# A change to a kernel

A Trainium2 kernel in raw Bass. Each change is traced through the code before it is run; then its result is given, and at the end why.

## The inputs

The reference program's inputs, by name, type and shape:

~~~text
L0_attn_x: float32 [8, 512, 128]
L0_attn_w_qkv: float32 [128, 384]
L0_attn_w_out: float32 [128, 128]
L0_ffn_router_w: float32 [7, 128]
L0_ffn_w_gate: float32 [7, 128, 512]
L0_ffn_w_up: float32 [7, 128, 512]
L0_ffn_w_down: float32 [7, 512, 128]
L0_ffn_sw_gate: float32 [1, 128, 512]
L0_ffn_sw_up: float32 [1, 128, 512]
L0_ffn_sw_down: float32 [1, 512, 128]
L1_attn_W_qkv: float32 [384, 128]
L1_attn_W_out: float32 [128, 128]
L1_ffn_gate_W: float32 [128, 8]
L1_ffn_gate_b: float32 [8]
L1_ffn_W1: float32 [8, 128, 256]
L1_ffn_b1: float32 [8, 256]
L1_ffn_W2: float32 [8, 256, 128]
L1_ffn_b2: float32 [8, 128]
L1_ffn_ln_gamma: float32 [128]
L1_ffn_ln_beta: float32 [128]
~~~

## The kernel

This version passes the check below. Parts that the changes do not touch are left out, as marked.

~~~python
from contextlib import ExitStack
import concourse.bass as bass
from concourse import mybir
F32 = mybir.dt.float32
BF16 = mybir.dt.bfloat16
U32 = mybir.dt.uint32
I32 = mybir.dt.int32
ALU = mybir.AluOpType
ACT = mybir.ActivationFunctionType
AX = mybir.AxisListType
P = 128
D = 128
S = 512
B = 8
NT = S // P
H = 16
DH = D // H
HG = 4
NG = H // HG
DIL = 4
# ... lines 21 to 26 stand in the diff
KC = 10
EPS = 1e-5
def attention(nc, X, const, w, scratch, causal, due=None):
    L = "c" if causal else "w"
    KINDS = 1 if causal else 3
    U = 8 if causal else 12
    R = U // HG
    SMU = HG * NT
    MROWS = KINDS * HG * SPLIT
    CUT = 2 if causal else 4
    AHEAD = SMU * (U - CUT) // U
    NE = 2 * HG
    VC = 0 if causal else KC
    with nc.cleanup_on_exit(), ExitStack() as ctx:
        def sb(name, shape, dt=F32):
            return ctx.enter_context(nc.sbuf_tensor(L + name, shape, dt))
        def sem(name):
            return nc.alloc_semaphore(name=L + name)
        QS = sb("qs", [P, H, S], BF16)
        KS = sb("ks", [P, H, S], BF16)
        ML = sb("ml", [SPLIT, 2, 2 * HG, S], BF16)
        E = sb("e", [P, NE, 2 * S])
        V = sb("v", [P, NT, H, 2 * VC + VW])
        VP = V if causal else sb("vp", [P, DIL, H, VW])
        VS = sb("vs", [P, 2, NT, D])
# ... lines 52 to 55 left out
        xnT = sb("xnT", [P, S])
        QK = sb("qk", [P, 2, S])
        QR = sb("qr", [P, 2, S])
        PT = sb("pt", [P, 2, SPLIT, S], BF16)
        TQ = sb("tq", [P, 2, S])
        M = sb("m", [P, HG, NT, NT * DIL])
        MD = sb("md", [P, HG, NT, NT * DIL])
        NM = sb("nm", [P, KINDS * HG, NT])
        NR = sb("nr", [P, KINDS * HG, NT])
        MT = sb("mt", [P, NT, MROWS], BF16)
        MR = sb("mr", [MROWS, S], BF16)
        OS = sb("os", [P, 2, S])
        JUNK = sb("junk", [P, 4, S], BF16) if causal else None
        RL = sb("rl", [P, NT, KINDS * HG, 1])
        PR = sb("pr", [P, NT, KINDS * HG, DH])
        ON = sb("on", [P, NT, D])
        OT = sb("ot", [P, S])
        ST = ctx.enter_context(nc.psum_tensor(L + "st", [P, 2, 2 * S], F32))
# ... lines 74 to 80 stand in the diff
        s_pow = sem("pow")
        s_pj = sem("pj")
        s_vs = sem("vs")
        s_rope = sem("rope")
        s_xt = sem("xt")
# ... lines 86 to 89 left out
        s_vc = sem("vc")
        s_sm = sem("sm")
        s_mx = sem("mx")
# ... lines 93 to 99 stand in the diff
        s_tri = sem("tri")
        s_pv = sem("pv")
        s_ev = sem("ev")
        s_no = sem("no")
# ... lines 104 to 110 stand in the diff
        if due:
            s_yg = [sem(f"yg{i}") for i in range(2)]
        sdram, mdram = scratch
        SLOTS = B * NG
        def slot(n):
# ... lines 116 to 118 left out
            early = [round(i * AHEAD / (U - CUT)) for i in range(U - CUT + 1)]
            at = {}
            def put(i, name, which, *args):
                if 0 <= which < (B if name in SEQ else SLOTS):
                    at.setdefault(i, []).append((name, which, *args))
            put(1, "pv", n - 1, R - 1)
            put(5, "pv", n, 0)
            if causal:
                put(2, "evac", n - 1)
                put(3, "sel", n - 1)
                put(CUT - 1, "maxima", n + 1)
                put(CUT + 1, "rows", n + 1)
                if g == 0:
                    if b == 0:
                        put(0, "norm_stats", 1)
# ... lines 134 to 172 left out
            else:
# ... lines 174 to 191 left out
                if g == 1:
                    put(0, "proj", b + 1, 1)
                    put(0, "parts_out", b + 1, 0)
                    put(1, "part1", b + 1, 1)
                    put(2, "left1", b + 1, 1)
                    put(8, "part2", b + 1, 1)
                    put(8, "left2", b + 1, 1)
                    put(7, "parts_out", b + 1, 1)
                    put(half, "vcopy", b, 3)
                if g == 2:
                    put(0, "stacks", b + 1, 0)
                    put(0, "stacks", b + 1, 1)
                    put(1, "values", b + 1, 0)
                    put(9, "values", b + 1, 1)
                if g == 3:
                    put(0, "stacks", b + 1, 2)
                    put(0, "vcopy", b + 1, 0)
                    put(0, "vcopy", b + 1, 1)
            ev = at.get(-1, [])
            for i in range(U):
                ev.append(("scores", n, i))
                if i < CUT and n + 1 < SLOTS:
                    ev += [("smax", n + 1, AHEAD + j) for j in range(late[i], late[i + 1])]
                if i >= CUT and n + 2 < SLOTS:
# ... lines 216 to 225 stand in the diff
                order += [("rot", 0, side), ("join", 0, side)]
            order += [("part1", 0, side), ("left1", 0, side), ("part2", 0, side), ("left2", 0, side), ("parts_out", 0, side)]
        order += [("stacks", 0, 0), ("stacks", 0, 1), ("stacks", 0, 2), ("values", 0, 0)]
        if not causal:
            order.append(("values", 0, 1))
        order += [("vcopy", 0, 0), ("vcopy", 0, 1)]
        if due:
            order.append(("early", 1))
        order += [("smax", 0, j) for j in range(SMU)]
        order += [("maxima", 0), ("rows", 0)]
        order += [("smax", 1, j) for j in range(AHEAD)]
        order.append(("ready", 0))
        for n in range(SLOTS):
# ... lines 239 to 244 stand in the diff
                "xT": lambda: (s_xt, n + 1),
                "proj": lambda: (s_rope, 4 * n + 2 * more[0] + 1) if causal else (s_pj, 2 * n + more[0] + 1),
                "rot": lambda: (s_rope, 4 * n + 2 * more[0] + 2),
                "values": lambda: (s_vs, NV * n + more[0] + 1),
                "rows": lambda: (s_mr, n + 1),
                "sel": lambda: (s_no, NNO * n + 2),
                "heads_T": lambda: (s_ot, n + 1),
                "out_proj": lambda: (s_res, n + 1),
            }[name]()
        def walk(eng, handlers):
            turn = -1
            for e in order:
# ... lines 257 to 265 stand in the diff
        def window(x, t):
            n = P // DIL
            return x.rearrange("p (f i) -> p f i", f=DIL)[:, :, t * n:(t + 1) * n]
# ... lines 269 to 275 left out
        def _(pe):
            def xT(b, turn):
                pe.wait_ge(s_ln, 2 * b + 2)
                for t in range(NT):
                    m = pe.transpose(MI[:, t * P:(t + 1) * P], xn[:, t, :], const["ident"])
# ... lines 281 to 295 stand in the diff
                if j == 0:
                    pe.wait_ge(s_rd[g], 32 * b + 32)
                if n or j >= 2:
                    pe.wait_ge(s_mx, SMU * n + j - 1)
                keys = (t + 1) * P if causal else S
                pe.matmul(SM[:, j % 2, 0:keys], QS[0:MR0, h, t * P:(t + 1) * P], KS[0:MR0, h, 0:keys], start=True,
                          stop=True, skip_group_check=True).then_inc(s_sm, 1)
            def rows(n, g, b, turn):
                pe.wait_ge(s_ms, 4 * n + 4)
                out = MI[0:MROWS, 0:S // 2].bitcast(BF16)
                for t in range(NT):
                    m = pe.transpose(out[:, t * P:(t + 1) * P], MT[:, t, :], const["ident_b"])
                m.then_inc(s_full, 1)
            def scores(n, g, b, turn, i):
# ... lines 310 to 312 left out
                if i == 0:
                    pe.wait_ge(s_ml, 16 * MRD * (n + 1))
                if n or i >= 2:
                    pe.wait_ge(s_ex, U * n + i - 1)
# ... lines 317 to 323 stand in the diff
                        at = kind * S
                        pe.matmul(st[:, at:at + S], const["ones_b"][0:SPLIT, :], ML[:, g % 2, kind * HG + hs, :],
                                  start=True, stop=False, skip_group_check=True)
                        for t in range(NT):
                            q, k, out = QS[0:MR0, h, :], KS[0:MR0, h, :], st[:, at:at + S]
                            if kind == 0:
                                q, k, out = window(q, t), k[:, t * P:(t + 1) * P], window(out, t)
                            else:
                                q, k, out = q[:, t * P:(t + 1) * P], k[:, t::DIL], out[:, t * P:(t + 1) * P]
                            m = pe.matmul(out, k, q, start=False, stop=(t == NT - 1), skip_group_check=True)
# ... lines 334 to 340 stand in the diff
                pe.wait_ge(s_tri if causal else s_ex, U * n + HG * (r + 1))
                if r == 0:
                    pe.wait_ge(s_vc, n + 1)
                    if n:
                        pe.wait_ge(s_ev, n)
                if not causal and r == 0:
                    for kind in range(2):
                        for t in range(NT):
                            for hs in range(HG):
                                out = OA[VW * hs:VW * (hs + 1), :]
                                e = E[:, e_slot(g, hs), kind * S:(kind + 1) * S]
                                if kind == 0:
                                    out, e = window(out, t), window(e, t)
                                    val = V[:, t, g * HG + hs, 2 * VC:2 * VC + VW]
                                else:
                                    out, e = out[:, t * P:(t + 1) * P], e[:, t * P:(t + 1) * P]
                                    val = VP[:, t, g * HG + hs, :]
                                m = pe.matmul(out, val, e, start=(kind == 0 and t == 0), stop=False,
                                              skip_group_check=True)
                else:
                    blocks = cols(r) if causal else [(2 * (r - 1) + c, c * S, S) for c in range(2)]
                    for kb, at, width in blocks:
                        for hs in range(HG):
                            m = pe.matmul(OA[VW * hs:VW * (hs + 1), S - width:S], V[:, kb, g * HG + hs, 0:VW],
                                          E[:, e_slot(g, HG * r + hs), at:at + width],
                                          start=(causal and kb == 0), stop=(kb == NT - 1), skip_group_check=True)
                m.then_inc(s_pv, 1)
            def sel(n, g, b, turn):
                pe.wait_ge(s_ev, n + 1)
                c = KINDS * HG * OC
                for t in range(NT):
                    m = pe.matmul(MI[:, c * t:c * (t + 1)], OS[:, g % 2, t * P:(t + 1) * P], const["pick"][:, 0:c],
                                  start=True, stop=True, skip_group_check=True)
                m.then_inc(s_full, 1)
            def heads_T(b, turn):
                pe.wait_ge(s_no, NNO * NG * (b + 1))
                for t in range(NT):
                    m = pe.transpose(MI[:, t * P:(t + 1) * P], ON[:, t, :], const["ident"])
                m.then_inc(s_full, 1)
            def out_proj(b, turn):
                pe.wait_ge(s_ot, b + 1)
                for t in range(NT):
                    m = pe.matmul(MI[:, t * P:(t + 1) * P], OT[:, t * P:(t + 1) * P], w["out"], start=True, stop=True)
                m.then_inc(s_full, 1)
            walk(pe, dict(xT=xT, proj=proj, rot=rot, values=values, smax=smax, rows=rows, scores=scores, pv=pv,
                          sel=sel, heads_T=heads_T, out_proj=out_proj))
        @block.scalar
        def _(act):
# ... lines 389 to 397 stand in the diff
                act.activation(out, got, ACT.Copy).then_inc(done, 1)
            def to_phases(out, got):
                return out.rearrange("p (f i) -> p f i", f=DIL), got.rearrange("p (i f) -> p f i", f=DIL)
            def from_phases(out, got):
                return out.rearrange("p (i f) -> p f i", f=DIL), got.rearrange("p (f i) -> p f i", f=DIL)
            def proj(b, turn, side):
                if causal:
# ... lines 405 to 411 stand in the diff
                else:
                    act.wait_ge(s_pj, 2 * b + side + 1)
                if b:
                    act.wait_ge(s_pw[side], 16 * SPLIT * SPLIT * b)
                act.activation(PT[:, side, 0, :], QK[:, side, :], ACT.Copy).then_inc(s_pa[side], 1)
            def part2(b, turn, side):
                act.wait_ge(s_pt[side], NPT * b + NPT - 1)
                act.activation(PT[:, side, 1, :], QR[:, side, :], ACT.Copy).then_inc(s_pa[side], 1)
# ... lines 420 to 426 stand in the diff
                if U * n + i >= NE:
                    act.wait_ge(s_pv, R * n + r - 1)
                width = (sum(c[2] for c in cols(r)) if causal else 2 * S)
                act.activation(E[:, e_slot(g, i), 0:width], ST[:, (U * g + i) % 2, 0:width], ACT.Exp, scale=SCALE
                               ).then_inc(s_ex, 1)
            def evac(n, g, b, turn):
                act.wait_ge(s_pv, R * n + R)
                if n >= 2:
# ... lines 435 to 441 stand in the diff
            def norm_stats(b, turn):
                if due:
                    dve.wait_ge(s_yg[b % 2], 16 * 2 * NT * (b // 2 + 1))
# ... lines 445 to 450 left out
            def norm_rows(b, turn):
                dve.wait_ge(s_pow, 2 * b + 2)
                if b:
                    dve.wait_ge(s_xt, b)
                for t in range(NT):
                    m = dve.tensor_scalar(xn[:, t, :], X[:, b * NT + t, :], mv[:, t, 0:1], rstd[:, t:t + 1],
                                          ALU.subtract, ALU.mult)
                m.then_inc(s_ln, 1)
            def rotate(b, turn, side, second):
                dve.wait_ge(s_full, turn + 1)
                out = TQ[:, 0, :] if not second else TQ[:, 1, :]
                if side:
# ... lines 463 to 469 stand in the diff
                    rotate(b, turn, side, 0)
            def rot(b, turn, side):
                rotate(b, turn, side, 1)
# ... lines 473 to 479 stand in the diff
                    if SMU * n + j >= 4:
                        dve.wait_ge(s_mx, SMU * n + j - 3)
                    dve.tensor_tensor_reduce(JUNK[:, j % 4, 0:keys], SM[:, j % 2, 0:keys], const["mask_wide"][:, S - keys:S], 1.0,
# ... lines 483 to 487 left out
            def maxima(n, g, b, turn):
                dve.wait_ge(s_mx, SMU * (n + 1))
                if causal:
# ... lines 491 to 500 left out
                own = bass.AP(M, 0, [[HG * NT * step, P], [NT * step, HG], [step + 1, DIL], [DIL, NT]])
                dve.tensor_reduce(NM[:, 2 * HG:3 * HG, :], own, AX.X, ALU.max, negate=True).then_inc(s_mp, 1)
# ... lines 503 to 506 left out
                dve.wait_ge(s_mp, 4 * n + 4)
                maxima_parts(n)
# ... lines 509 to 515 stand in the diff
                        dve.tensor_copy(part[:, i], last[:, :, :]).then_inc(s_ms, 1)
                        dve.wait_ge(s_ms, 4 * n + 2 * i + 1)
                    to = NR[:, :, :] if i == 0 else part[:, SPLIT - 1]
                    if i < SPLIT - 1:
                        dve.tensor_tensor(to, last[:, :, :], part[:, i], ALU.subtract).then_inc(s_ms, 1)
                    if i == 0:
                        dve.wait_ge(s_ms, 4 * n + 2)
# ... lines 523 to 529 stand in the diff
                k = KINDS * HG
                got = MI[:, 0:NT * k * OC].rearrange("p (t k c) -> p t k c", t=NT, k=k)
                dve.reciprocal(RL[:, :, :, :], got[:, :, :, DH:OC]).then_inc(s_no, 1)
                dve.wait_ge(s_no, NNO * n + 1)
                if b:
                    dve.wait_ge(s_ot, b)
                out = ON[:, :, g * HG * DH:(g + 1) * HG * DH]
                to = out.rearrange("p t (h c) -> p t h c", h=HG) if causal else PR[:, :, :, :]
                dve.tensor_tensor(to, got[:, :, :, 0:DH], RL[:, :, :, :].broadcast_to([P, NT, k, DH]), ALU.mult
                                  ).then_inc(s_no, 1)
                if causal:
                    return
                dve.wait_ge(s_no, NNO * n + 2)
                dve.tensor_reduce(out, PR[:, :, :, :].rearrange("p t (k h) c -> p t (h c) k", k=KINDS), AX.X,
                                  ALU.add).then_inc(s_no, 1)
            def out_proj(b, turn):
# ... lines 546 to 553 stand in the diff
            def results(b, turn, t, j):
                if j:
                    pool.wait_ge(s_yg[b % 2], 16 * 2 * NT * (b // 2) + 16 * (NT + t))
                gather(b, t, j)
            def gather(b, t, j):
                at = bass.IndirectOffsetOnAxis(ap=due[0][:, j, b * NT + t:b * NT + t + 1], axis=0)
                pool.indirect_dma_start(X[:, b * NT + t, :], None, due[1], at, compute_op=ALU.add
                                        ).then_inc(s_yg[b % 2], 16)
            def early(b, turn):
# ... lines 563 to 567 left out
            if due:
                early(0, None)
            def norm_rows(b, turn):
                pool.wait_ge(s_ln, 2 * b + 1)
# ... lines 572 to 585 stand in the diff
            def left1(b, turn, side):
                pool.wait_ge(s_pa[side], 2 * b + 1)
                pool.tensor_tensor(QR[:, side, :], QK[:, side, :], PT[:, side, 0, :], ALU.subtract).then_inc(s_pt[side], 1)
            def left2(b, turn, side):
                pool.wait_ge(s_pa[side], 2 * b + 2)
                pool.tensor_tensor(PT[:, side, 2, :], QR[:, side, :], PT[:, side, 1, :], ALU.subtract).then_inc(s_pt[side], 1)
            def vcopy(b, turn, g):
                pool.wait_ge(s_vs, NV * (b + 1))
                if b:
                    pool.wait_ge(s_pv, R * (NG * (b - 1) + g + 1))
                for which, (val, c) in enumerate(layouts):
                    m = pool.tensor_copy(val[:, :, g * HG:(g + 1) * HG, c:c + DH],
                                         VS[:, which, :, g * HG * DH:(g + 1) * HG * DH].rearrange(
                                             "p t (h c) -> p t h c", h=HG))
                m.then_inc(s_vc, 1)
            def scores(n, g, b, turn, i):
                if not causal:
                    return
                pool.wait_ge(s_ex, U * n + i + 1)
                (_, at, width), (_, at2, _) = cols(i // HG)
# ... lines 606 to 621 stand in the diff
                    for c in range(SPLIT):
                        r = (a * SPLIT + c) * DH
                        sp.dma_start(sdram[side, r:r + DH].rearrange("d h n -> h d n"),
                                     PT[:, side, (a, c)[side], :]).then_inc(s_pw[side], 16)
            def stacks(b, turn, g):
                if b:
                    sp.wait_ge(s_st, U * (NG * (b - 1) + g + 1))
                for side, dst in ((0, QS), (1, KS)):
                    sp.wait_ge(s_pw[side], 16 * SPLIT * SPLIT * (b + 1))
                    sp.dma_start(dst[0:KR, g * HG:(g + 1) * HG, :], sdram[side, :, g * HG:(g + 1) * HG, :]
# ... lines 632 to 647 stand in the diff
    p = np.arange(P)
    big = np.float32(1e30)
    freqs = (1.0 / np.float32(10000.0) ** (np.arange(0, DH, 2, dtype=np.float32) / DH)).astype(np.float32)
    angle = np.outer(freqs[(p % DH) // 2], np.arange(S, dtype=np.float32)).astype(np.float32)
    pick = np.zeros((P, 3, HG, OC), np.float32)
    for k in range(3):
        for h in range(HG):
            for c in range(OC):
                pick[h * VW + KC * k + c, k, h, c] = 1.0
    parts = {
# ... lines 658 to 661 left out
        "pick": pick.reshape(P, 3 * HG * OC),
# ... lines 663 to 678 left out
    at, n = {}, 0
    for name, a in parts.items():
        at[name] = (n, n + a.shape[1])
        n += a.shape[1]
    return np.concatenate([a.astype(np.float32) for a in parts.values()], axis=1), at
def setup(nc, ctx, c_dram, at, x_dram, X, w0qkv, w0out, w1qkv, w1out):
    def sb(name, shape, dt=F32):
        return ctx.enter_context(nc.sbuf_tensor(name, shape, dt))
    C = sb("const", [P, c_dram.shape[1]])
# ... lines 688 to 693 left out
    const = {name: C[:, a:b] for name, (a, b) in at.items()}
# ... lines 695 to 697 left out
    with nc.cleanup_on_exit(), ExitStack() as inner:
# ... lines 699 to 704 left out
        def _(sp):
# ... lines 706 to 717 left out
        def _(dve):
# ... lines 719 to 726 left out
            dve.tensor_scalar(turned[:, :, 0], pairs[:, :, 1], -1.0, None, ALU.mult).then_inc(s_v, 1)
            dve.tensor_copy(turned[:, :, 1], pairs[:, :, 0]).then_inc(s_v, 1)
        @block.tensor
        def _(pe):
# ... lines 731 to 745 left out
TOP = 8
# ... lines 747 to 753 left out
IN_ROW = 2 * D + 4
Z0 = IN_ROW
MID_ROW = Z0 + D
TT = B * NT
CAP = B * S + P
UN = 4
EBITS = 3
RBITS = 9
# ... lines 762 to 764 left out
class Steps:
    def __init__(self, eng, sem):
        self.eng, self.sem, self.n = eng, sem, 0
    def wait(self):
        if self.n:
            self.eng.wait_ge(self.sem, self.n)
# ... lines 771 to 779 left out
class Routing:
    def __init__(self, nc, ctx, name, const, experts, together, blocks):
        def sb(n, shape, dt=F32):
            return ctx.enter_context(nc.sbuf_tensor(name + n, shape, dt))
        self.const, self.E, self.together, self.N = const, experts, together, blocks
# ... lines 785 to 811 left out
    def choose(self, st, dve, lo, hi):
        wide = [P, hi - lo, TOP]
        V, EQ, LOW, HOT = self.V[:, lo:hi, :], self.EQ[:, lo:hi, :], self.LOW[:, lo:hi], self.HOT[:, :, lo:hi, :]
# ... lines 815 to 853 left out
        E, N, const = self.E, self.N, self.const
# ... lines 855 to 897 left out
    def scatter(self, pool, x, rows, sem, j, tiles):
        for t in tiles:
            at = bass.IndirectOffsetOnAxis(ap=self.IDX[:, j, t:t + 1], axis=0)
            pool.indirect_dma_start(rows, at, x(t), None).then_inc(sem, 16)
def mixture0(nc, X, const, rows_dram, results_dram, SLOT, router, gate, up, down, sgate, sup, sdown):
    with nc.cleanup_on_exit(), ExitStack() as ctx:
        def sb(name, shape, dt=F32):
            return ctx.enter_context(nc.sbuf_tensor("a" + name, shape, dt))
# ... lines 906 to 915 left out
def route_and_share(nc, X, const, route, SLOT, SOURCE, weights, rows_dram, router, gate, up, down, sgate, sup, sdown):
    WG, WU, WD = weights
    with nc.cleanup_on_exit(), ExitStack() as ctx:
        def sb(name, shape, dt=F32):
            return ctx.enter_context(nc.sbuf_tensor("a" + name, shape, dt))
        def sem(name):
            return nc.alloc_semaphore(name="a" + name)
        def ps(name, shape):
            return ctx.enter_context(nc.psum_tensor("a" + name, shape, F32))
# ... lines 925 to 927 left out
        XT = sb("xT", [P, B * S])
        W12 = sb("w12", [P, 2, TT])
        PLACE = sb("place", [P, 2, TT])
        WHICH = sb("which", [P, 2, TT], U32)
# ... lines 932 to 942 left out
        G = ps("g", [P, 2, S])
        U = ps("u", [P, 2, S])
# ... lines 945 to 963 left out
        s_xt = sem("xt")
# ... lines 965 to 978 left out
        TH = TT // 2
# ... lines 980 to 1014 left out
        def walk(handlers):
            for event in events():
                if event[0] in handlers:
                    handlers[event[0]](*event[1:])
        block = ctx.enter_context(nc.Block())
        @block.vector
        def _(dve):
# ... lines 1022 to 1040 left out
            def shift_(b):
                dve.wait_ge(s_rs, 2 * b + 2)
                dve.scalar_tensor_tensor(shift[:, b % 4, :], mv[:, b % 4, :, 0], -1.0, rstd[:, b % 4, :], ALU.mult,
                                         ALU.mult).then_inc(s_sh, 1)
# ... lines 1045 to 1076 left out
            def invert(i):
                for m in range(4 * i, 4 * i + 4):
# ... lines 1079 to 1081 left out
                    dve.tensor_scalar(HB[:, m % RING, :], const["block"], BLOCK[:, j, t:t + 1], TOKEN[:, j, t:t + 1],
                                      ALU.is_equal, ALU.mult).then_inc(s_hb, 1)
            def hidden(n):
# ... lines 1085 to 1087 left out
                dve.tensor_tensor(HT[:, n % 2, :], SG[:, n % 2, :], U[:, n % 2, :], ALU.mult).then_inc(s_h, 1)
# ... lines 1089 to 1101 left out
        def _(sp):
# ... lines 1103 to 1110 left out
            def place(h):
                sp.wait_ge(s_xn, (h + 1) * B // 2)
                sp.wait_ge(s_r, marks["weighed", h])
                for j in range(2):
                    at = j * B * S + h * TH * P
# ... lines 1116 to 1121 left out
        def _(pe):
# ... lines 1123 to 1125 left out
            def turn(b):
                pe.wait_ge(s_xt0, b + 1)
                if b:
                    pe.wait_ge(s_xt, b)
# ... lines 1130 to 1132 left out
            def logits(b):
                pe.wait_ge(s_xt, b + 1)
# ... lines 1135 to 1141 left out
            def gate_(n):
# ... lines 1143 to 1145 left out
                if k == 0:
                    pe.wait_ge(s_xt, b + 1)
# ... lines 1148 to 1170 left out
        def _(act):
# ... lines 1172 to 1178 left out
            def turn(b):
                act.wait_ge(s_tp, b + 1)
                act.copy(XT[:, b * S:(b + 1) * S], TP[:, :]).then_inc(s_xt, 1)
# ... lines 1182 to 1192 left out
        def _(pool):
# ... lines 1194 to 1211 left out
def routed_pass(nc, const, table, source, weights, rows, results):
    L = "ab"
# ... lines 1214 to 1218 left out
    with nc.cleanup_on_exit(), ExitStack() as ctx:
        def sb(name, shape, dt=F32):
            return ctx.enter_context(nc.sbuf_tensor(L + name, shape, dt))
        def sem(name):
            return nc.alloc_semaphore(name=L + name)
        def ps(name, shape):
            return ctx.enter_context(nc.psum_tensor(L + name, shape, F32))
# ... lines 1226 to 1233 left out
        TH = ps("th", [P, S])
# ... lines 1235 to 1237 left out
        s_tx, s_xt, s_up, s_sg, s_h, s_th, s_ht, s_y, s_ys = (sem(n) for n in (
# ... lines 1239 to 1245 left out
        def _(sp):
            for i in range(N):
                q = i % Q
                sp.wait_ge(s_ys, i + 1)
                sp.dma_start(results[i * P:(i + 1) * P], YS[:, q, :]).then_inc(s_out[q], 16)
# ... lines 1251 to 1253 left out
        def _(pe):
            def turn_rows(i):
                pe.wait_ge(s_in[i % Q], 16 * (i // Q) + 16)
                if i:
                    pe.wait_ge(s_xt, i)
                pe.transpose(TX[:, 0:P], XB[:, i % Q, 0:D], const["ident"]).then_inc(s_tx, 1)
            turn_rows(0)
            for i in range(N + 2):
                if i % UN == 0:
                    now = word(pe, i // UN)
                if i < N:
                    pe.wait_ge(s_xt, i + 1)
# ... lines 1266 to 1293 left out
        def _(act):
            for i in range(-1, N + 1):
# ... lines 1296 to 1300 left out
                if 0 <= i + 1 < N:
# ... lines 1302 to 1305 left out
                    act.copy(XT[:, j % 2, :], TX[:, 0:P]).then_inc(s_xt, 1)
# ... lines 1307 to 1313 left out
        def _(dve):
            for i in range(N + 2):
                if i < N:
# ... lines 1317 to 1319 left out
                    dve.tensor_tensor(HH[:, i % 2, :], SG[:, i % 2, :], UP[:, i % 2, 1, 0:F], ALU.mult).then_inc(s_h, 1)
# ... lines 1321 to 1329 left out
        def _(pool):
# ... lines 1331 to 1336 left out
def mixture1(nc, X, const, rounds, out_dram, gate_w, gate_b, w1, b1, w2, b2, gamma, beta):
    with nc.cleanup_on_exit(), ExitStack() as ctx:
        def sb(name, shape, dt=F32):
            return ctx.enter_context(nc.sbuf_tensor("b" + name, shape, dt))
# ... lines 1341 to 1352 left out
def route_gate(nc, X, const, route, weights, rounds, gate_w, gate_b, w1, b1, w2, b2, gamma, beta):
    W1, W2, B1, B2, GA, BE = weights
    with nc.cleanup_on_exit(), ExitStack() as ctx:
        def sb(name, shape, dt=F32):
            return ctx.enter_context(nc.sbuf_tensor("b" + name, shape, dt))
        def sem(name):
            return nc.alloc_semaphore(name="b" + name)
        def ps(name, shape):
            return ctx.enter_context(nc.psum_tensor("b" + name, shape, F32))
# ... lines 1362 to 1397 left out
        def _(dve):
# ... lines 1399 to 1412 left out
            for b in range(B):
# ... lines 1414 to 1418 left out
                dve.scalar_tensor_tensor(shift[:, b % 3, :], mv[:, b % 3, :, 0], -1.0, rstd[:, b % 3, :], ALU.mult,
                                         ALU.mult).then_inc(s_sh, 1)
            st = Steps(dve, s_r)
            wide = [P, TT, TOP]
            V = route.V[:, :, :]
# ... lines 1424 to 1443 left out
        def _(sp):
# ... lines 1445 to 1456 left out
            for r, width in enumerate((IN_ROW, MID_ROW)):
                for e in range(NE1):
                    at = sp.value_load(route.PAD[0:1, r, e:e + 1], min_val=0, max_val=TOP * CAP - P)
                    sp.dma_start(rounds[r][bass.ds(at, P)], ZE[:, 0:width]).then_inc(s_pad, 16)
# ... lines 1461 to 1464 left out
        def _(pe):
# ... lines 1466 to 1487 left out
        def _(act):
# ... lines 1489 to 1505 left out
        def _(pool):
# ... lines 1507 to 1533 left out
def expert_pass(nc, r, const, table, weights, GA, rows, goal):
    L = f"b{r}"
    N = BLOCKS1
    Q = 16
    G = 4
# ... lines 1539 to 1541 left out
    width = MID_ROW if final else IN_ROW
    W1, W2, B1, B2 = weights
    with nc.cleanup_on_exit(), ExitStack() as ctx:
        def sb(name, shape, dt=F32):
            return ctx.enter_context(nc.sbuf_tensor(L + name, shape, dt))
        def sem(name):
            return nc.alloc_semaphore(name=L + name)
        def ps(name, shape):
            return ctx.enter_context(nc.psum_tensor(L + name, shape, F32))
        R = sb("r", [P, Q, MID_ROW])
# ... lines 1552 to 1561 left out
        TH = ps("th", [P, 2, S])
# ... lines 1563 to 1565 left out
        s_tx, s_xt, s_up, s_h, s_th, s_ht, s_y = (sem(n) for n in ("stx", "sxt", "sup", "sh", "sth", "sht", "sy"))
# ... lines 1567 to 1576 left out
        def _(sp):
            for i in range(N):
# ... lines 1579 to 1583 left out
                at = ((pair >> (RBITS * (i % 2))) & ((1 << RBITS) - 1)) * P
                sp.dma_start(R[:, q, 0:width], rows[bass.ds(at, P)]).then_inc(s_in[q], 16)
        @block.tensor
        def _(pe):
            def turn_rows(i):
                pe.wait_ge(s_in[i % Q], 16 * (i // Q) + 16)
                if i > 1:
                    pe.wait_ge(s_xt, i - 1)
                pe.transpose(TX[:, i % 2, 0:P], R[:, i % Q, 0:D], const["ident"]).then_inc(s_tx, 1)
            turn_rows(0)
            for i in range(N + 2):
                if i % UN == 0:
                    now = word(pe, i // UN)
                if i < N:
                    pe.wait_ge(s_xt, i + 1)
# ... lines 1599 to 1625 left out
        def _(act):
            for i in range(-1, N + 2 * G):
                if 0 <= i + 1 < N:
# ... lines 1629 to 1632 left out
                    act.copy(XT[:, j % 2, :], TX[:, j % 2, 0:P]).then_inc(s_xt, 1)
# ... lines 1634 to 1646 left out
        def _(dve):
            for i in range(N + 5):
# ... lines 1649 to 1661 left out
                if final and 0 <= i - 4 < N:
                    j = i - 4
                    dve.wait_ge(s_mv, j + 1)
                    dve.scalar_tensor_tensor(z0(j % Q), z0(j % Q), mv[:, j % (2 * G), 0:1], GA[:, :], ALU.subtract,
                                             ALU.mult).then_inc(s_u, 1)
# ... lines 1667 to 1672 left out
                if 0 <= i - 2 < N:
# ... lines 1674 to 1683 left out
                    else:
# ... lines 1685 to 1687 left out
                        dve.scalar_tensor_tensor(x, y, BOOST, x, ALU.mult, ALU.add).then_inc(s_bo, 1)
        @block.gpsimd
        def _(pool):
            def scatter(i):
                q = i % Q
                to = IN_TOKEN if final else IN_NEXT
                at = bass.IndirectOffsetOnAxis(ap=R[:, q, to:to + 1].bitcast(U32), axis=0)
# ... lines 1695 to 1697 left out
            def power(g):
                at = slice(g % 2 * G, (g % 2 + 1) * G)
# ... lines 1700 to 1702 left out
                pool.tensor_scalar(rstd[:, at], mv[:, at, 1], EPS, None, ALU.add).then_inc(s_rs, 1)
                pool.wait_ge(s_rs, 2 * g + 1)
                pool.tensor_tensor(rstd[:, at], rstd[:, at], const["minus_half"][:, 0:G], ALU.pow).then_inc(s_rs, 1)
# ... lines 1706 to 1724 left out
def build(nc, c, x, w0qkv, w0out, router, gate, up, down, sgate, sup, sdown, w1qkv, w1out, gate_w, gate_b, w1, b1, w2, b2,
          gamma, beta, out):
    at = constants()[1]
    with ExitStack() as ctx:
        X = ctx.enter_context(nc.sbuf_tensor("X", [P, B * NT, D], F32))
        const, attn0, attn1 = setup(nc, ctx, c, at, x, X, w0qkv, w0out, w1qkv, w1out)
# ... lines 1731 to 1735 left out
        results = nc.dram_tensor("results_0", [BLOCKS0 * P, D], F32).ap()
# ... lines 1737 to 1759 left out
~~~

## The check

Each version is built for the chip and then run in the instruction-level simulator with its race detector on. The run must end, and the outputs must be finite and agree with the reference within bounds. A version can fail by a data race, a semaphore race, a deadlock, NaN or inf, wrong values, a read of memory that it has not written, or a refusal by the build. The simulator fills memory that was never written with NaN and refuses most reads of bytes that still belong to an earlier tile.

## Change 1, to the kernel above

~~~diff
--- before.py
+++ after.py
@@ -21,6 +21,7 @@
 SPLIT = 3
 KR = SPLIT * SPLIT * DH
 MR0 = 96
+MR1 = MR0 + SPLIT
 SCALE = float(DH) ** -0.5
 VW = 32
 OC = DH + 1
@@ -74,7 +75,7 @@
         SM = ctx.enter_context(nc.psum_tensor(L + "sm", [P, 2, S], F32))
         OA = ctx.enter_context(nc.psum_tensor(L + "oa", [P, S], F32))
         MI = ctx.enter_context(nc.psum_tensor(L + "mi", [P, S], F32))
-        s_zero = sem("zero")
+        s_ones = sem("ones")
         s_init = sem("init")
         s_ln = sem("ln")
         s_bn = sem("bn")
@@ -93,7 +94,6 @@
         s_mp = sem("mp")
         s_ms = sem("ms")
         s_mr = sem("mr")
-        s_mw = sem("mw")
         s_ml = sem("ml")
         s_st = sem("st")
         s_ex = sem("ex")
@@ -104,7 +104,7 @@
         s_ot = sem("ot")
         s_res = sem("res")
         s_full = sem("full")
-        MRD = 1 if causal else 2
+        MRD = SPLIT if causal else 2 * SPLIT
         NNO = 2 if causal else 3
         NV = 1 if causal else 2
         NPT = 3 if causal else 2
@@ -216,10 +216,11 @@
                     ev += [("smax", n + 2, j) for j in range(early[i - CUT], early[i - CUT + 1])]
                 ev += at.get(i, [])
             return ev
-        SEQ = {"results", "early", "norm_stats", "norm_rows", "xT", "proj", "rot", "join", "part1", "left1", "part2", "left2",
+        SEQ = {"ones", "fill", "results", "early", "norm_stats", "norm_rows", "xT", "proj", "rot", "join", "part1", "left1", "part2", "left2",
                "parts_out", "stacks", "values", "vcopy", "heads_T", "out_proj"}
         BANK = {"xT", "proj", "rot", "values", "rows", "sel", "heads_T", "out_proj"}
         order = [("norm_stats", 0), ("norm_rows", 0), ("xT", 0)]
+        order = [("ones", 0), ("fill", 0)] + order if causal else order + [("ones", 0), ("fill", 0)]
         for side in range(2):
             order.append(("proj", 0, side))
             if causal:
@@ -239,6 +240,13 @@
             order += slot(n)
         order += [("pv", SLOTS - 1, R - 1), ("evac", SLOTS - 1), ("sel", SLOTS - 1), ("heads_T", B - 1), ("out_proj", B - 1)]
         turns = [e for e in order if e[0] in BANK]
+        def bank(b, name, which):
+            if b:
+                return MI[:, :]
+            if name == "values" and causal:
+                return OA[:, :]
+            k = 2 * which + (name == "rot") if causal else which + 2 * (name == "values")
+            return ST[:, k // 2, (k % 2) * S:(k % 2 + 1) * S]
         def emptied(turn):
             name, n, *more = turns[turn]
             return {
@@ -257,9 +265,11 @@
                 turn += e[0] in BANK
                 if e[0] == "ready" and eng is nc.tensor:
                     eng.wait_ge(s_init, 2 * NV)
+                    eng.wait_ge(s_ones, 1)
                 if e[0] not in handlers:
                     continue
-                if e[0] in BANK and eng is nc.tensor and turn:
+                own = e[0] in ("proj", "rot", "values") and e[1] == 0
+                if e[0] in BANK and eng is nc.tensor and turn and not own:
                     eng.wait_ge(*emptied(turn - 1))
                 of = (e[1],) if e[0] in SEQ else (e[1], e[1] % NG, e[1] // NG)
                 handlers[e[0]](*of, turn, *e[2:])
@@ -281,15 +291,18 @@
                 m.then_inc(s_full, 1)
             def proj(b, turn, side):
                 pe.wait_ge(s_xt, b + 1)
-                pe.matmul(MI[:, :], w["qkv"][:, side * D:(side + 1) * D], xnT[:, :], start=True, stop=True
+                pe.matmul(bank(b, "proj", side), w["qkv"][:, side * D:(side + 1) * D], xnT[:, :], start=True, stop=True
                           ).then_inc(s_full, 1)
             def rot(b, turn, side):
-                pe.matmul(MI[:, :], w["rot"][:, side * D:(side + 1) * D], xnT[:, :], start=True, stop=True
+                pe.wait_ge(s_xt, b + 1)
+                pe.matmul(bank(b, "rot", side), w["rot"][:, side * D:(side + 1) * D], xnT[:, :], start=True, stop=True
                           ).then_inc(s_full, 1)
             def values(b, turn, which):
+                pe.wait_ge(s_xt, b + 1)
+                to = bank(b, "values", which)
                 for t in range(NT):
                     tok = xnT[:, t * P:(t + 1) * P] if which == 0 else xnT[:, t::DIL]
-                    m = pe.matmul(MI[:, t * P:(t + 1) * P], tok, w["qkv"][:, 2 * D:3 * D], start=True, stop=True)
+                    m = pe.matmul(to[:, t * P:(t + 1) * P], tok, w["qkv"][:, 2 * D:3 * D], start=True, stop=True)
                 m.then_inc(s_full, 1)
             def smax(n, g, b, turn, j):
                 h, t = g * HG + j // NT, j % NT
@@ -317,7 +330,7 @@
                 st = ST[:, u % 2, :]
                 if causal:
                     for kb, at, width in cols(i // HG):
-                        m = pe.matmul(st[:, at:at + width], KS[:, h, kb * P:(kb + 1) * P], QS[:, h, kb * P:S],
+                        m = pe.matmul(st[:, at:at + width], KS[0:MR0, h, kb * P:(kb + 1) * P], QS[0:MR0, h, kb * P:S],
                                       start=True, stop=True, skip_group_check=True)
                 elif i < HG:
                     for kind in range(2):
@@ -334,7 +347,7 @@
                 else:
                     for c in range(2):
                         kb = 2 * (i // HG - 1) + c
-                        m = pe.matmul(st[:, c * S:(c + 1) * S], KS[:, h, kb * P:(kb + 1) * P], QS[:, h, :],
+                        m = pe.matmul(st[:, c * S:(c + 1) * S], KS[0:MR0, h, kb * P:(kb + 1) * P], QS[0:MR0, h, :],
                                       start=True, stop=True)
                 m.then_inc(s_st, 1)
             def pv(n, g, b, turn, r):
@@ -389,9 +402,8 @@
             def xT(b, turn):
                 if b:
                     act.wait_ge(s_vs, NV * b)
-                lay(turn, xnT[:, :], s_xt)
-            def lay(turn, out, done, order=None):
-                got = MI[:, :]
+                lay(turn, MI[:, :], xnT[:, :], s_xt)
+            def lay(turn, got, out, done, order=None):
                 if order and not causal:
                     out, got = order(out, got)
                 act.wait_ge(s_full, turn + 1)
@@ -405,7 +417,7 @@
                     return
                 if b:
                     act.wait_ge(s_pt[side], NPT * b)
-                lay(turn, QK[:, side, :], s_pj, None if side else to_phases)
+                lay(turn, bank(b, "proj", side), QK[:, side, :], s_pj, None if side else to_phases)
             def part1(b, turn, side):
                 if causal:
                     act.wait_ge(s_pt[side], NPT * b + 1)
@@ -420,7 +432,7 @@
             def values(b, turn, which):
                 if b:
                     act.wait_ge(s_vc, NG * b)
-                lay(turn, VS[:, which, :, :].rearrange("p t d -> p (t d)"), s_vs)
+                lay(turn, bank(b, "values", which), VS[:, which, :, :].rearrange("p t d -> p (t d)"), s_vs)
             def scores(n, g, b, turn, i):
                 act.wait_ge(s_st, U * n + i + 1)
                 r = i // HG
@@ -435,7 +447,7 @@
                     act.wait_ge(s_no, NNO * (n - 1))
                 act.activation(OS[:, g % 2, :], OA[:, :], ACT.Copy).then_inc(s_ev, 1)
             def heads_T(b, turn):
-                lay(turn, OT[:, :], s_ot, from_phases)
+                lay(turn, MI[:, :], OT[:, :], s_ot, from_phases)
             walk(act, dict(xT=xT, proj=proj, part1=part1, part2=part2, values=values, scores=scores, evac=evac, heads_T=heads_T))
         @block.vector
         def _(dve):
@@ -463,7 +475,7 @@
                     dve.wait_ge(s_pt[0], NPT * b + 1)
                 elif b:
                     dve.wait_ge(s_pt[1], NPT * (b - 1) + 1)
-                dve.tensor_tensor(out, MI[:, :], const["sin"] if second else const["cos"], ALU.mult
+                dve.tensor_tensor(out, bank(b, "rot" if second else "proj", side), const["sin"] if second else const["cos"], ALU.mult
                                   ).then_inc(s_rope, 1)
             def proj(b, turn, side):
                 if causal:
@@ -473,7 +485,7 @@
             def smax(n, g, b, turn, j):
                 hs, t = j // NT, j % NT
                 dve.wait_ge(s_sm, SMU * n + j + 1)
-                if causal and j == 0 and not (isinstance(n, int) and n == 0):
+                if causal and j == 0 and n:
                     dve.wait_ge(s_ms, 4 * n)
                 if causal:
                     keys = (t + 1) * P
@@ -509,7 +521,7 @@
             def maxima_parts(n):
                 if n:
                     dve.wait_ge(s_mr, n)
-                part = MT[:, :, :].rearrange("p t (k s) -> p s k t", s=SPLIT)
+                part = MT[:, :, :].rearrange("p t (s k) -> p s k t", s=SPLIT)
                 for i in range(SPLIT):
                     last = NM if i == 0 else NR
                     if i < SPLIT - 1:
@@ -523,7 +535,7 @@
             def rows(n, g, b, turn):
                 dve.wait_ge(s_full, turn + 1)
                 if n:
-                    dve.wait_ge(s_mw, 16 * n)
+                    dve.wait_ge(s_ml, 16 * MRD * n)
                 dve.tensor_copy(MR[:, :], MI[0:MROWS, 0:S // 2].bitcast(BF16)).then_inc(s_mr, 1)
             def sel(n, g, b, turn):
                 dve.wait_ge(s_full, turn + 1)
@@ -546,8 +558,9 @@
                 dve.wait_ge(s_full, turn + 1)
                 now = X[:, bass.ds(b * NT, NT), :].rearrange("p t d -> p (t d)")
                 dve.tensor_tensor(now, now, MI[:, :], ALU.add).then_inc(s_res, 1)
-            dve.memset(QS[:, :, :], 0.0).then_inc(s_zero, 1)
-            walk(dve, dict(norm_stats=norm_stats, norm_rows=norm_rows, proj=proj, rot=rot, smax=smax, maxima=maxima,
+            def ones(b, turn):
+                dve.memset(KS[MR0:MR1, :, :], -1.0 if causal else 1.0).then_inc(s_ones, 1)
+            walk(dve, dict(ones=ones, norm_stats=norm_stats, norm_rows=norm_rows, proj=proj, rot=rot, smax=smax, maxima=maxima,
                            rows=rows, sel=sel, out_proj=out_proj))
         @block.gpsimd
         def _(pool):
@@ -572,14 +585,13 @@
                 pool.tensor_scalar(rstd[:, :], mv[:, :, 1], EPS, None, ALU.add).then_inc(s_pow, 1)
                 pool.wait_ge(s_pow, 2 * b + 1)
                 pool.tensor_tensor(rstd[:, :], rstd[:, :], const["minus_half"][:, 0:NT], ALU.pow).then_inc(s_pow, 1)
-            norm_rows(0, None)
-            pool.memset(KS[:, :, :], -1.0 if causal else 1.0).then_inc(s_zero, 1)
             layouts = ((V, 2 * VC),) if causal else ((V, 2 * VC), (VP, KC))
-            for val, _ in layouts:
-                pool.memset(val[:, :, :, :], 0.0).then_inc(s_init, 1)
-            pool.wait_ge(s_init, NV)
-            for val, c in layouts:
-                pool.memset(val[:, :, :, c + DH:c + OC], float(KINDS)).then_inc(s_init, 1)
+            def fill(b, turn):
+                for val, _ in layouts:
+                    pool.memset(val[:, :, :, :], 0.0).then_inc(s_init, 1)
+                pool.wait_ge(s_init, NV)
+                for val, c in layouts:
+                    pool.memset(val[:, :, :, c + DH:c + OC], float(KINDS)).then_inc(s_init, 1)
             def join(b, turn, side):
                 pool.wait_ge(s_rope, 4 * b + 2 * side + 2)
                 pool.tensor_tensor(QK[:, side, :], TQ[:, 0, :], TQ[:, 1, :], ALU.add).then_inc(s_pt[side], 1)
@@ -606,16 +618,12 @@
                 e = E[:, e_slot(g, i), 0:2 * at2].rearrange("p (c q) -> p c q", c=2)[:, :, 0:P]
                 pool.affine_select(e, e, [[0, 2], [1, P]], ALU.is_ge, 0.0, base=0, channel_multiplier=-1
                                    ).then_inc(s_tri, 1)
-            def later_rows(b, turn):
-                if b:
-                    norm_rows(b, turn)
-            walk(pool, dict(results=results, early=early, norm_rows=later_rows, join=join, left1=left1, left2=left2, vcopy=vcopy, scores=scores))
+            walk(pool, dict(results=results, early=early, fill=fill, norm_rows=norm_rows, join=join, left1=left1, left2=left2, vcopy=vcopy, scores=scores))
         @block.sync
         def _(sp):
-            sp.wait_ge(s_zero, 2)
             def parts_out(b, turn, side):
                 sp.wait_ge(s_pt[side], NPT * (b + 1))
-                if side == 0 and not (isinstance(b, int) and b == 0):
+                if side == 0 and b:
                     for g in range(NG):
                         sp.wait_ge(s_rd[g], 32 * b)
                 for a in range(SPLIT):
@@ -632,16 +640,15 @@
                                  ).then_inc(s_rd[g], 16)
             def rows(n, g, b, turn):
                 sp.wait_ge(s_mr, n + 1)
-                if n:
-                    sp.wait_ge(s_ml, 16 * MRD * n)
-                sp.dma_start(mdram, MR[:, :]).then_inc(s_mw, 16)
-                sp.wait_ge(s_mw, 16 * (n + 1))
                 if n >= 2:
                     sp.wait_ge(s_st, U * (n - 1))
-                rows_ = mdram.rearrange("(k s) n -> s k n", s=SPLIT)
-                sp.dma_start(QS[MR0:MR0 + SPLIT, g * HG:(g + 1) * HG, :], rows_[:, 0:HG, :]).then_inc(s_ml, 16)
-                if not causal:
-                    sp.dma_start(ML[:, g % 2, :, :], rows_[:, HG:3 * HG, :]).then_inc(s_ml, 16)
+                for i in range(SPLIT):
+                    k = KINDS * HG * i
+                    sp.dma_start(QS[MR0 + i:MR0 + i + 1, g * HG:(g + 1) * HG, :],
+                                 MR[k:k + HG, :]).then_inc(s_ml, 16)
+                    if not causal:
+                        sp.dma_start(ML[i:i + 1, g % 2, :, :],
+                                     MR[k + HG:k + 3 * HG, :]).then_inc(s_ml, 16)
             walk(sp, dict(parts_out=parts_out, stacks=stacks, rows=rows))
 def constants():
     import numpy as np
~~~

### Trace

1. Hunks in the diff's order.
- Constants: adds `MR1 = MR0 + SPLIT` = 99.
- Semaphores: `s_zero` becomes `s_ones`, `s_mw` is dropped, `MRD` goes from 1/2 to 3/6.
- Order: `ones` and `fill` become sequence events, first when causal, after `xT` otherwise.
- `bank()`: batch 0's proj, rot and values go to halves of ST, or to OA for causal values.
- `walk`: `ready` also waits on `s_ones`, and batch 0's own events skip `emptied`.
- PE: proj, rot and values use `bank`, with added `s_xt` waits.
- Scores: operands go from all 128 partitions to `0:MR0`.
- ACT: `lay` takes its source.
- DVE: `rotate` reads `bank`; smax's guard is simplified; `part` goes from (k s) to (s k); `rows` waits on `s_ml`.
- DVE: the memset of all QS is removed; `ones` writes `KS[96:99]`.
- Pool: the memset of all KS is removed; the V memsets move into `fill`; `norm_rows(0)` moves into the walk.
- SP: the wait on `s_zero` is removed; `rows` sends MR directly to QS and ML without mdram.

2. Batch 0 banks. When causal, `k = 2 * which + (name == "rot")` gives 0..3: proj side 0 in ST[0] first half, rot 0 in its second half, side 1 in ST[1]. These are four distinct 2 KiB banks. In the windowed kernel k is 0,1 for proj and 2,3 for values, again distinct. Can a later PE write to ST overtake a reader? Scores 0 waits `pe.wait_ge(s_ml, 16 * MRD * (n + 1))`, and its bytes come from MR, after `rows` and the smax work. The `rows` turn is not `own`, so PE waits `emptied(turn - 1)`, which is the last values event: `s_vs` reaching 1 or 2. The proj and rot readers precede parts and stacks, on which smax waits through `s_rd[g]`. Scores therefore follows every batch 0 reader of ST. OA's causal values are read before `s_vs` 1, and pv(0) comes after `s_vc`, itself after `s_vs`. This closes.

3. Is `xT` in MI safe when `rows` 0 writes MI? proj waits `s_xt` 1, and ACT increments it after reading MI. PE runs `rows` later in its program, so the MI read is over. Events `rot` and `values` now also carry an `s_xt` wait. Batch 1's xT waits on the preceding turn as before.

4. Max rows. `part[:, s]` now covers columns s*KINDS*HG + k, so after the transpose MR partition `KINDS*HG*s + k` holds part s of kind-head k. The copy takes `k = KINDS * HG * i`: causal 0, 4, 8; windowed 0, 12, 24, with ML from 4..11, 16..23, 28..35. MROWS is 12 or 36, so the last slice ends in bounds. Each trip adds 16 once (causal) or twice (windowed), giving 48 or 96 per slot, equal to `16 * MRD`. DVE overwrites MR after `16 * MRD * n`, the full total, so every copy has read. ML slot reuse has `n >= 2` with `s_st` at U*(n-1). Counts agree. The destination of the form [1, HG, S] against a source [HG, S] holds equal element counts; the builder's shape handling is not printed.

5. `fill`: Pool zeros V, waits `s_init` NV, then writes the ones columns, ending at 2*NV. PE's `ready` waits 2*NV. `vcopy` writes on Pool follow `fill` in the same walk, in other columns than the ones; for the zeroed columns, the `s_init` wait lies between. `norm_rows(0)` is in the walk through `order`'s second entry, so the rstd work is still done.

6. Scores operands. Formerly `KS[:, h, ...]` against `QS[:, h, ...]` took in partitions 96..98, holding the max parts in QS and -1 or 1 in KS. Now `KS[0:MR0...]` ends at 95. Does the max still enter? For causal scores and for windowed i >= HG, no; the DMA into QS rows 96..98 has no reader in these lines. The normalisation divides by the sum of the same exponentials, so a uniform shift cancels unless exp overflows or underflows. The size of the scores is not shown, so this alone is a possible inf rather than a certain one. The windowed i < HG path still subtracts through ML.

7. Who writes each partition of `0:96` in QS and KS? DH = 128 // 16 = 8, so KR = 3 * 3 * 8 = 72. `sp.dma_start(dst[0:KR, g * HG:(g + 1) * HG, :], ...)` writes partitions 0..71 of both. `parts_out` uses `r = (a * SPLIT + c) * DH`, last range 64..72, consistent with 72 rows in sdram. `ones` writes KS 96..98; `rows` writes QS 96..98. That leaves 72..95 in each tensor.

8. Question: did anything printed fill 72..95? Before, `dve.memset(QS[:, :, :], 0.0)` put 0 there and `pool.memset(KS[:, :, :], ...)` put -1 or 1, so those 24 rows contributed 0 to each product. Both lines are removed, with the SP wait that ordered them before the DMAs. No new line takes over: `fill` touches only V and VP, and `ones` starts at 96. The left-out runs inside attention show no visible writer of these rows.

9. First reader, slot 0, j = 0: PE waits `s_rd[0]` at 32, then `pe.matmul(SM[:, j % 2, 0:keys], QS[0:MR0, h, ...], KS[0:MR0, h, 0:keys], ...)`. It contracts over partitions 0..95, of which 72..95 were never written in either operand under their names. The Trainium skill's TensorE page gives a matmul as lhsT.T @ rhs, so every one of the 96 rows enters each sum; no mask removes the 24. Where the bytes belonged to an earlier tensor the read is refused. Every schedule reaches this, since no wait can supply a missing writer.

10. `ones` itself: memset from partition 96 over 3 partitions, before `ready`, disjoint from the stacks DMA into 0..71. It is ordered for PE by `s_ones`. It does not touch the gap.

11. Weighing. Banks, counts and layouts close. The lost max subtraction is conditional and later. The unwritten rows 72..95 of QS and KS are met by the first smax matmul on every schedule. The forecast is a refusal for reading memory never written.

Verdict before the run: it reads memory that it has not written, or goes out of bounds (chance of passing: 4 in 100).

### Result

The version read memory that it had not written, or went out of bounds.

~~~text
RuntimeError: Attempt to read data for sbuf tensor wqs (id: 15) accessed memory that's potentially conflicting with
  - w1raw (line 706, 
~~~

## Trying a fix

Steps 7 to 9 found this fault: `wqs` is the windowed QS, whose rows 72..95 the first smax reads unwritten, over bytes that `w1raw` (line 706; message cut there) held. Maxima therefore move to rows 72..74, and scores take `0:MR1`, mending step 6.

~~~diff
--- before.py
+++ after.py
@@ -21,5 +21,5 @@
 SPLIT = 3
 KR = SPLIT * SPLIT * DH
-MR0 = 96
+MR0 = KR
 MR1 = MR0 + SPLIT
 SCALE = float(DH) ** -0.5
@@ -331,5 +331,5 @@
                 if causal:
                     for kb, at, width in cols(i // HG):
-                        m = pe.matmul(st[:, at:at + width], KS[0:MR0, h, kb * P:(kb + 1) * P], QS[0:MR0, h, kb * P:S],
+                        m = pe.matmul(st[:, at:at + width], KS[0:MR1, h, kb * P:(kb + 1) * P], QS[0:MR1, h, kb * P:S],
                                       start=True, stop=True, skip_group_check=True)
                 elif i < HG:
@@ -348,5 +348,5 @@
                     for c in range(2):
                         kb = 2 * (i // HG - 1) + c
-                        m = pe.matmul(st[:, c * S:(c + 1) * S], KS[0:MR0, h, kb * P:(kb + 1) * P], QS[0:MR0, h, :],
+                        m = pe.matmul(st[:, c * S:(c + 1) * S], KS[0:MR1, h, kb * P:(kb + 1) * P], QS[0:MR1, h, :],
                                       start=True, stop=True)
                 m.then_inc(s_st, 1)
@@ -560,5 +560,5 @@
                 dve.tensor_tensor(now, now, MI[:, :], ALU.add).then_inc(s_res, 1)
             def ones(b, turn):
-                dve.memset(KS[MR0:MR1, :, :], -1.0 if causal else 1.0).then_inc(s_ones, 1)
+                dve.memset(KS[64:MR1, :, :], -1.0 if causal else 1.0).then_inc(s_ones, 1)
             walk(dve, dict(ones=ones, norm_stats=norm_stats, norm_rows=norm_rows, proj=proj, rot=rot, smax=smax, maxima=maxima,
                            rows=rows, sel=sel, out_proj=out_proj))
@@ -622,4 +622,5 @@
         @block.sync
         def _(sp):
+            sp.wait_ge(s_ones, 1)
             def parts_out(b, turn, side):
                 sp.wait_ge(s_pt[side], NPT * (b + 1))
~~~

Smax contracts rows 0..71, all written by stacks. Scores add rows 72..74, written by `rows` in QS and `ones` in KS. The memset starts at 64 and so overlaps the stacks rows 64..71; SP's new wait orders it first. DVE reaches `ones` without needing SP, so no cycle arises. The remaining risk is a left-out use of `MR0` or a second fault that this read hid. Chance of passing: 86 in 100.

The patched version passed the check.

The run confirms that the first fault is gone and that no other one stopped the check; the patched version was not run on a chip. The patch cures the fault. Widening the scores to `0:MR1` was not run alone. The widening reaches the causal scores and the windowed ones with i >= HG; the windowed scores with i < HG keep `0:MR0` and add no rows 72..74, since their maxima come through ML. SP's wait stands before everything, so in the windowed kernel it also orders the first `parts_out` after `ones`, although that event does not touch KS. Placed in `stacks`, before its first DMA, the wait would order only the DMAs from there on. In the causal kernel DVE runs `ones` before the rotations that `parts_out` depends on, so that order holds without the wait. The rest of the change stays.

## Why change 1 failed

A matmul contracts every partition that its operands name, as the TensorE page of the Trainium skill gives it (lhsT.T @ rhs), so each of those rows needs a writer in both operands. Before the change the two full memsets under `s_zero` gave the gap rows one. The simulator's refusal of another tensor's bytes decides the case; on a chip the leftover bytes would enter each sum (not run).

The trace in hindsight. Steps 7 to 9 decided it and hold: 72 written rows against 96 read, with both full memsets gone. The run ended in the refusal, not in NaN.

Step 5 is wrong for the causal order: "through `order`'s second entry". There `ones` and `fill` are put in front, so `("norm_rows", 0)` is fourth; it is second in the windowed one.

Step 8 leaned on left-out lines for "no visible writer"; the result bears it out for QS, and the printed part of the message does not name KS. Step 4's doubt over the [1, HG, S] copy is settled for the builder, since the patched version keeps those lines and passes. Step 6's lost maximum is, by the code, a possible second fault; the patched version lacks it, as those scores read `0:MR1`. Whether exp would overflow without it was not tried.

To carry over. When a change removes a memset or another filling write, list what the remaining writes cover and compare it with what each reader takes. For a matmul that is every partition it contracts over, in both operands.
